# Feed-forward phase on ScalarE: conversion of streamed weight units split into two steps, and reordered against the rounding of the gated activations

A Trainium2 kernel in raw Bass, reviewed for correctness before it was run.

## The reference

~~~python
import numpy as np
import jax
import jax.numpy as jnp
def _softmax(x, axis=-1):
    return jax.nn.softmax(x, axis=axis)
def _gelu(x):
    return jax.nn.gelu(x, approximate=True)
def _silu(x):
    return jax.nn.silu(x)
def _sigmoid(x):
    return jax.nn.sigmoid(x)
def _layernorm(x, axis=-1, eps=1e-05):
    m = jnp.mean(x, axis=axis, keepdims=True)
    v = jnp.var(x, axis=axis, keepdims=True)
    return (x - m) / jnp.sqrt(v + eps)
def _scatter_add(tgt, idx, src, axis=0):
    return tgt.at[idx].add(src)
def _segment_sum(src, seg, n):
    return jax.ops.segment_sum(src, seg, n)
kernel_name = 'mk_decoder_postln_d1_seqx_r8_524810'
def setup_inputs(seed: int=0):
    np.random.seed(seed)
    _w = jnp.asarray
    def _rec_inputs():
        import jax
        import jax.numpy as jnp
        _rk = jax.random.key(seed)
        x = -0.0003929 + 0.9999 * jax.random.normal(jax.random.fold_in(_rk, 1), (8, 128, 512), jnp.float32)
        _lenS = 128 - jax.random.randint(jax.random.fold_in(_rk, 7), (8,), 0, max(1, 128 // 4) + 1, jnp.int32)
        _lenS2 = 128 - jax.random.randint(jax.random.fold_in(_rk, 8), (8,), 0, max(1, 128 // 4) + 1, jnp.int32)
        _ctx_4096P = jax.random.normal(jax.random.fold_in(_rk, 11), (8, 16, 512), jnp.float32)
        _ctx_4096c = jax.random.dirichlet(jax.random.fold_in(_rk, 511), 0.3 * jnp.ones((16,), jnp.float32), (8, 128))
        _ctx_4096t = jnp.einsum('bsk,bkd->bsd', _ctx_4096c, _ctx_4096P)
        _ctx_4096t = _ctx_4096t * jax.lax.rsqrt(jnp.mean(jnp.square(_ctx_4096t)) + 1e-12) * 0.953939
        ctx_4096 = 2.81802e-05 + 1.00001 * (_ctx_4096t + 0.3 * jax.random.normal(jax.random.fold_in(_rk, 611), (8, 128, 512), jnp.float32))
        pos_BxS2 = jnp.broadcast_to(jnp.arange(128, dtype=jnp.int32), (8, 128))
        _validS = jnp.arange(128)[None, :] < _lenS[:, None]
        _validS2 = jnp.arange(128)[None, :] < _lenS2[:, None]
        _causal = jnp.tril(jnp.ones((128, 128), dtype=bool))
        mask_BxSxS2_ik0 = jnp.where(jnp.broadcast_to(_validS2[:, None, :], (8, 128, 128)), 0, 1).astype(jnp.int32)
        return (x, ctx_4096, pos_BxS2, mask_BxSxS2_ik0)
    x, ctx_4096, pos_BxS2, mask_BxSxS2_ik0 = _rec_inputs()
    def _L0_attn_setup():
        import jax, jax.numpy as jnp
        import numpy as np
        BATCH, SEQ, HIDDEN = (2, 512, 512)
        HEADS, HEAD_DIM, BLOCK = (32, 128, 32)
        LAYER_IDX, N_LAYERS = (1, 32)
        EPS = 1e-05
        def _decays():
            base = 1.0 / 2.0 ** (8.0 / HEADS)
            exponent = jnp.arange(HEADS, dtype=jnp.float32) + 1.0
            factor = 1.0 - LAYER_IDX / (N_LAYERS - 1 + 1e-05) + 1e-05
            slope = (base ** exponent * factor)[:, None, None]
            r = jnp.arange(BLOCK, dtype=jnp.float32) + 1.0
            q_decay = jnp.exp(-slope * r[:, None])
            k_decay = jnp.exp(-slope * (BLOCK - r)[:, None])
            diff = r[:, None] - r[None, :]
            diag = slope[None] * diff[None, None]
            diag = jnp.where(diag >= 0, -diag, -jnp.inf)
            diag_decay = jnp.exp(diag)
            block_decay = jnp.exp(-slope * BLOCK)
            return (q_decay, k_decay, diag_decay, block_decay)
        key = jax.random.key(seed)
        ks = jax.random.split(key, 5)
        s = 0.02
        return {'hidden_states': jax.random.normal(ks[0], (BATCH, SEQ, HIDDEN), jnp.float32), 'qkv_w': jax.random.normal(ks[1], (3 * HEADS * HEAD_DIM, HIDDEN), jnp.float32) * s, 'out_w': jax.random.normal(ks[2], (HIDDEN, HEADS * HEAD_DIM), jnp.float32) * s, 'gate_w': jax.random.normal(ks[3], (HEADS * HEAD_DIM, HIDDEN), jnp.float32) * s, 'norm_w': jnp.ones((HEADS * HEAD_DIM,), jnp.float32)}
    _L0_attn_all = _L0_attn_setup()
    _L0_attn_in = {k: v for k, v in _L0_attn_all.items() if k in ('qkv_w', 'out_w', 'gate_w', 'norm_w')}
    del _L0_attn_all
    def _L0_xattn_setup():
        import jax, jax.numpy as jnp
        import numpy as np
        B, S, E = (2, 256, 512)
        H, KVH, D = (32, 8, 128)
        GROUPS = H // KVH
        MAX_POS = 512
        ROPE_THETA = 10000.0
        def _rope_tables(max_pos, dim, theta):
            inv_freq = 1.0 / theta ** (jnp.arange(0, dim, 2, dtype=jnp.float32) / dim)
            t = jnp.arange(max_pos, dtype=jnp.float32)
            freqs = jnp.einsum('i,j->ij', t, inv_freq)
            emb = jnp.concatenate([freqs, freqs], axis=-1)
            return (jnp.cos(emb), jnp.sin(emb))
        def _rotate_half(x):
            x1, x2 = (x[..., :x.shape[-1] // 2], x[..., x.shape[-1] // 2:])
            return jnp.concatenate([-x2, x1], axis=-1)
        key = jax.random.key(seed)
        ks = jax.random.split(key, 8)
        scale_w = 1.0 / np.sqrt(E)
        query = jax.random.normal(ks[0], (B, S, E), dtype=jnp.float32)
        k_in = jax.random.normal(ks[1], (B, S, E), dtype=jnp.float32)
        v_in = jax.random.normal(ks[2], (B, S, E), dtype=jnp.float32)
        position_ids = jnp.broadcast_to(jnp.arange(S, dtype=jnp.int64), (B, S))
        src_mask = jnp.tril(jnp.ones((S, S), dtype=jnp.int32))
        src_mask = jnp.broadcast_to(src_mask, (B, S, S))
        Wq = jax.random.normal(ks[3], (E, H * D), dtype=jnp.float32) * scale_w
        Wk = jax.random.normal(ks[4], (E, KVH * D), dtype=jnp.float32) * scale_w
        Wv = jax.random.normal(ks[5], (E, KVH * D), dtype=jnp.float32) * scale_w
        Wo = jax.random.normal(ks[6], (H * D, E), dtype=jnp.float32) * scale_w
        return {'query': query, 'key': k_in, 'value': v_in, 'position_ids': position_ids, 'src_mask': src_mask, 'Wq': Wq, 'Wk': Wk, 'Wv': Wv, 'Wo': Wo}
    _L0_xattn_all = _L0_xattn_setup()
    _L0_xattn_in = {k: v for k, v in _L0_xattn_all.items() if k in ('Wq', 'Wk', 'Wv', 'Wo')}
    del _L0_xattn_all
    def _L0_ffn_setup():
        import jax, jax.numpy as jnp
        import numpy as np
        DIM = 512
        HIDDEN = 1376
        B, S = (4, 256)
        def _qlinear(x, w_int, scale):
            w = w_int.astype(x.dtype) * scale
            return jnp.einsum('bsd,hd->bsh', x, w)
        key = jax.random.key(seed)
        k_x, k_g, k_u, k_d = jax.random.split(key, 4)
        x = jax.random.normal(k_x, (B, S, DIM), dtype=jnp.float32)
        w_gate = jax.random.randint(k_g, (HIDDEN, DIM), -127, 128, dtype=jnp.int32)
        w_up = jax.random.randint(k_u, (HIDDEN, DIM), -127, 128, dtype=jnp.int32)
        w_down = jax.random.randint(k_d, (DIM, HIDDEN), -127, 128, dtype=jnp.int32)
        scale_gate = jnp.float32(0.01)
        scale_up = jnp.float32(0.01)
        scale_down = jnp.float32(0.01)
        return {'x': x, 'w_gate': w_gate, 'w_up': w_up, 'w_down': w_down, 'scale_gate': scale_gate, 'scale_up': scale_up, 'scale_down': scale_down}
    _L0_ffn_all = _L0_ffn_setup()
    _L0_ffn_in = {k: v for k, v in _L0_ffn_all.items() if k in ('w_gate', 'w_up', 'w_down', 'scale_gate', 'scale_up', 'scale_down')}
    del _L0_ffn_all
    return {'x': x, 'ctx_4096': ctx_4096, 'pos_BxS2': pos_BxS2, 'mask_BxSxS2_ik0': mask_BxSxS2_ik0, 'L0_attn_qkv_w': _L0_attn_in['qkv_w'], 'L0_attn_out_w': _L0_attn_in['out_w'], 'L0_attn_gate_w': _L0_attn_in['gate_w'], 'L0_attn_norm_w': _L0_attn_in['norm_w'], 'L0_xattn_Wq': _L0_xattn_in['Wq'], 'L0_xattn_Wk': _L0_xattn_in['Wk'], 'L0_xattn_Wv': _L0_xattn_in['Wv'], 'L0_xattn_Wo': _L0_xattn_in['Wo'], 'L0_ffn_w_gate': _L0_ffn_in['w_gate'], 'L0_ffn_w_up': _L0_ffn_in['w_up'], 'L0_ffn_w_down': _L0_ffn_in['w_down'], 'L0_ffn_scale_gate': _L0_ffn_in['scale_gate'], 'L0_ffn_scale_up': _L0_ffn_in['scale_up'], 'L0_ffn_scale_down': _L0_ffn_in['scale_down']}
def reference(x, ctx_4096, pos_BxS2, mask_BxSxS2_ik0, L0_attn_qkv_w, L0_attn_out_w, L0_attn_gate_w, L0_attn_norm_w, L0_xattn_Wq, L0_xattn_Wk, L0_xattn_Wv, L0_xattn_Wo, L0_ffn_w_gate, L0_ffn_w_up, L0_ffn_w_down, L0_ffn_scale_gate, L0_ffn_scale_up, L0_ffn_scale_down):
    import jax
    import jax.numpy as jnp
    def _L0_attn_ref(hidden_states, qkv_w, out_w, gate_w, norm_w):
        import jax, jax.numpy as jnp
        import numpy as np
        BATCH, SEQ, HIDDEN = (2, 512, 512)
        HEADS, HEAD_DIM, BLOCK = (32, 128, 32)
        LAYER_IDX, N_LAYERS = (1, 32)
        EPS = 1e-05
        def _decays():
            base = 1.0 / 2.0 ** (8.0 / HEADS)
            exponent = jnp.arange(HEADS, dtype=jnp.float32) + 1.0
            factor = 1.0 - LAYER_IDX / (N_LAYERS - 1 + 1e-05) + 1e-05
            slope = (base ** exponent * factor)[:, None, None]
            r = jnp.arange(BLOCK, dtype=jnp.float32) + 1.0
            q_decay = jnp.exp(-slope * r[:, None])
            k_decay = jnp.exp(-slope * (BLOCK - r)[:, None])
            diff = r[:, None] - r[None, :]
            diag = slope[None] * diff[None, None]
            diag = jnp.where(diag >= 0, -diag, -jnp.inf)
            diag_decay = jnp.exp(diag)
            block_decay = jnp.exp(-slope * BLOCK)
            return (q_decay, k_decay, diag_decay, block_decay)
        b, s, _ = hidden_states.shape
        h, d, bs = (HEADS, HEAD_DIM, BLOCK)
        nb = s // bs
        q_decay, k_decay, diag_decay, block_decay = _decays()
        qkv = jax.nn.silu(hidden_states @ qkv_w.T)
        qkv = qkv.reshape(b, s, h, 3, d)
        q = jnp.moveaxis(qkv[:, :, :, 0], 2, 1)
        k = jnp.moveaxis(qkv[:, :, :, 1], 2, 1)
        v = jnp.moveaxis(qkv[:, :, :, 2], 2, 1)
        def to_blocks(x):
            return jnp.moveaxis(x.reshape(b, h, nb, bs, d), 2, 0)
        qb, kb, vb = (to_blocks(q), to_blocks(k), to_blocks(v))
        def step(kv, blk):
            cq, ck, cv = blk
            scores = jnp.einsum('bhnd,bhmd->bhnm', cq, ck) * diag_decay
            intra = jnp.einsum('bhnm,bhmd->bhnd', scores, cv)
            inter = jnp.einsum('bhnd,bhde->bhne', cq * q_decay, kv)
            kv_next = kv * block_decay + jnp.einsum('bhnd,bhne->bhde', ck * k_decay, cv)
            return (kv_next, intra + inter)
        kv0 = jnp.zeros((b, h, d, d), hidden_states.dtype)
        _, out_blocks = jax.lax.scan(step, kv0, (qb, kb, vb))
        attn = jnp.moveaxis(out_blocks, 0, 2)
        attn = attn.reshape(b, h, s, d).transpose(0, 2, 1, 3).reshape(b, s, h * d)
        xf = attn.astype(jnp.float32)
        xf = xf * jax.lax.rsqrt(jnp.mean(xf * xf, axis=-1, keepdims=True) + EPS)
        normed = norm_w * xf.astype(attn.dtype)
        gate = jax.nn.sigmoid(hidden_states @ gate_w.T)
        return gate * normed @ out_w.T
    def _L0_xattn_ref(query, key, value, position_ids, src_mask, Wq, Wk, Wv, Wo):
        import jax, jax.numpy as jnp
        import numpy as np
        B, S, E = (2, 256, 512)
        H, KVH, D = (32, 8, 128)
        GROUPS = H // KVH
        MAX_POS = 512
        ROPE_THETA = 10000.0
        def _rope_tables(max_pos, dim, theta):
            inv_freq = 1.0 / theta ** (jnp.arange(0, dim, 2, dtype=jnp.float32) / dim)
            t = jnp.arange(max_pos, dtype=jnp.float32)
            freqs = jnp.einsum('i,j->ij', t, inv_freq)
            emb = jnp.concatenate([freqs, freqs], axis=-1)
            return (jnp.cos(emb), jnp.sin(emb))
        def _rotate_half(x):
            x1, x2 = (x[..., :x.shape[-1] // 2], x[..., x.shape[-1] // 2:])
            return jnp.concatenate([-x2, x1], axis=-1)
        nb, q_len, _ = query.shape
        q = (query @ Wq).reshape(nb, q_len, H, D).transpose(0, 2, 1, 3)
        k = (key @ Wk).reshape(nb, q_len, KVH, D).transpose(0, 2, 1, 3)
        v = (value @ Wv).reshape(nb, q_len, KVH, D).transpose(0, 2, 1, 3)
        cos_t, sin_t = _rope_tables(MAX_POS, D, ROPE_THETA)
        cos = cos_t[position_ids][:, None]
        sin = sin_t[position_ids][:, None]
        q = q * cos + _rotate_half(q) * sin
        k = k * cos + _rotate_half(k) * sin
        k = jnp.repeat(k, GROUPS, axis=1)
        v = jnp.repeat(v, GROUPS, axis=1)
        scores = jnp.einsum('bhqd,bhkd->bhqk', q, k) / jnp.sqrt(jnp.float32(D))
        mask = src_mask[:, None]
        scores = jnp.where(mask == 0, jnp.float32(-1000000000.0), scores)
        attn = jax.nn.softmax(scores, axis=-1)
        x = jnp.einsum('bhqk,bhkd->bhqd', attn, v)
        x = x.transpose(0, 2, 1, 3).reshape(nb, q_len, H * D)
        return x @ Wo
    def _L0_ffn_ref(x, w_gate, w_up, w_down, scale_gate, scale_up, scale_down):
        import jax, jax.numpy as jnp
        import numpy as np
        DIM = 512
        HIDDEN = 1376
        B, S = (4, 256)
        def _qlinear(x, w_int, scale):
            w = w_int.astype(x.dtype) * scale
            return jnp.einsum('bsd,hd->bsh', x, w)
        x_gate = _qlinear(x, w_gate, scale_gate)
        x_up = _qlinear(x, w_up, scale_up)
        x_mid = jax.nn.silu(x_gate) * x_up
        x_out = _qlinear(x_mid, w_down, scale_down)
        return x_out
    x = _layernorm(x + _L0_attn_ref(x, L0_attn_qkv_w, L0_attn_out_w, L0_attn_gate_w, L0_attn_norm_w), axis=-1)
    x = _layernorm(x + _L0_xattn_ref(x, ctx_4096, ctx_4096, pos_BxS2, mask_BxSxS2_ik0, L0_xattn_Wq, L0_xattn_Wk, L0_xattn_Wv, L0_xattn_Wo), axis=-1)
    x = _layernorm(x + _L0_ffn_ref(x, L0_ffn_w_gate, L0_ffn_w_up, L0_ffn_w_down, L0_ffn_scale_gate, L0_ffn_scale_up, L0_ffn_scale_down), axis=-1)
    return x
_drawn_inputs = setup_inputs
def setup_inputs(seed=0):
    import zlib
    import numpy as np
    out = dict(_drawn_inputs(seed))
    spreads = {'L0_attn_norm_w': (1.0, 0.2)}
    factors = {}
    for name, (base, spread) in spreads.items():
        noise = np.random.default_rng([zlib.crc32(name.encode()), seed]).standard_normal(out[name].shape)
        drawn = base * np.exp(spread * noise) if base else spread * noise
        out[name] = jnp.asarray(drawn.astype(out[name].dtype))
    for name, factor in factors.items():
        out[name] = (out[name] * factor).astype(out[name].dtype)
    return out
~~~

## The kernel before

This version passed the check below.

Parts that the change does not touch are left out, as marked.

~~~python
import numpy as np
import concourse.bass as bass
from concourse import mybir
FP32 = mybir.dt.float32
FP32R = mybir.dt.float32r
INT32 = mybir.dt.int32
ALU = mybir.AluOpType
ACT = mybir.ActivationFunctionType
AX = mybir.AxisListType
P = 128
BATCH, SEQ, DIM = 8, 128, 512
TOK = BATCH * SEQ
KC = DIM // P
HEADS = 32
PAIRS = HEADS // 2
KV_HEADS = 8
GROUP = HEADS // KV_HEADS
HIDDEN = 1376
HCHUNKS = -(-HIDDEN // P)
POSITIONS = 512
ROPE_THETA = 10000.0
LN_EPS = 1e-5
RMS_EPS = 1e-5
SM_SCALE = float(1.0 / np.sqrt(np.float32(P)))
MASKED = float(-1e9 * np.sqrt(np.float32(P)))
UNMASKED = 3.0e38
HALF = TOK // 2
X_PARTS = (slice(0, 2 * P), slice(2 * P, HALF), slice(HALF, TOK))
RING = 5
RING_F = 3
EXACT = 2048.0
UNITS_PAIR, JOBS_PAIR = 10, 12
U_FRONT0, U_LOOP_A = 0, 4
J_FRONT0 = 0
J_TABLES = J_FRONT0 + 4
J_LOOP_A = J_TABLES + 2
J_OUTS_A = J_LOOP_A + JOBS_PAIR * (PAIRS - 1) + 4
U_B = U_LOOP_A + UNITS_PAIR * (PAIRS - 1) + 6
J_K0 = J_OUTS_A + 4
J_V0, J_Q0, J_Q1, J_T0, J_Q2, J_T1 = (J_K0 + n for n in range(1, 7))
J_LOOP_B = J_T1 + 1
UNITS_KV, JOBS_KV = 10, 18
U_LOOP_B = U_B + 5
ROPES_KV, R_LOOP_B = 5, 4
HALVED_KV, H_LOOP_B = 6, 5
J_LAST_B = J_LOOP_B + JOBS_KV * (KV_HEADS - 1)
J_TAIL_B = J_LAST_B + 7
U_F = U_LOOP_B + UNITS_KV * (KV_HEADS - 1) + 5
J_F0 = J_TAIL_B + 4
J_LOOP_F = J_F0 + 2
UNITS_F, JOBS_F = 3, 4
J_TAIL_F = J_LOOP_F + JOBS_F * (HCHUNKS - 2)
J_OUTS_F = J_TAIL_F + 2
HALVED_JOBS = H_LOOP_B + HALVED_KV * (KV_HEADS - 1) + 1 + 1
UF_LOOP = 2
UF_TOTAL = UF_LOOP + UNITS_F * (HCHUNKS - 1) + 1
SCAN = UF_TOTAL * DIM // PAIRS
# ... lines 58 to 61 left out
def build(nc, x_t, x_rows, ctx_t, pos, mask, weights, ffn_weights, ffn_scan, ffn_scales, norm_w, decay, rope_table,
# ... lines 63 to 139 left out
    proj = [nc.alloc_psum_tensor(f"proj{s}", [P, TOK], FP32) for s in range(2)]
    ps_s = nc.alloc_psum_tensor("ps_s", [P, TOK], FP32)
    ps_o = nc.alloc_psum_tensor("ps_o", [P, TOK], FP32)
# ... lines 143 to 153 left out
    raw_in = [sem(f"raw_in{s}") for s in range(RING)]
    rawf_in = [sem(f"rawf_in{s}") for s in range(RING_F)]
    stored = sem("stored")
    w_hi_done = sem("w_hi_done")
# ... lines 158 to 227 left out
    with nc.Block() as block:
        @block.sync
        def _(sp):
# ... lines 231 to 265 left out
            sp.wait_ge(w_lo_done, U_F)
            for m in range(RING_F):
                sp.dma_start(ffn_i[:, m, :], ffn_weights[m, :, :]).then_inc(rawf_in[m], 16)
            with sp.Fori(1, UF_TOTAL // RING_F) as r:
                for s in range(RING_F):
                    sp.wait_ge(w_lo_done, r * RING_F + (U_F - RING_F + s + 1))
                    sp.dma_start(ffn_i[:, s, :], ffn_weights[bass.ds(r * RING_F + s, 1), :, :].squeeze(0))\
                        .then_inc(rawf_in[s], 16)
            for c in range(BATCH):
# ... lines 275 to 278 left out
        def _(pool):
# ... lines 280 to 310 left out
            with pool.Fori(U_LOOP_B // RING, U_F // RING) as r:
                for s in range(RING):
                    lo_of_unit(r * RING + s, s)
            with pool.Fori(0, UF_TOTAL // RING_F) as r:
                for s in range(RING_F):
                    lo_of_unit(r * RING_F + (U_F + s), s)
        @block.scalar
        def _(act):
# ... lines 319 to 356 left out
            def square(h):
                act.wait_ge(pv_done, h + 1)
                act.wait_ge(sq_sum_done, h + 1)
                nc.scalar.activation(squares[:, :], ps_o[:, :], ACT.Square).then_inc(squares_done, 1)
            def y_hi_of(h, hd, before):
                act.wait_ge(y_done, h + 1)
                if before is not None:
                    wait_job(act, before)
                nc.scalar.activation(y_hi[:, hd, :], y_raw[:, :], ACT.Copy).then_inc(y_hi_done, 1)
            def back(i, last=False):
# ... lines 367 to 399 left out
            pair_unit(0, 3)
            silu_head(k_sb, one_job(J_FRONT0 + 3), None)
            pair_unit(0, 4)
            for n, dst in enumerate((cos_t, sin_t)):
                s, _, m = one_job(J_TABLES + n)
                wait_job(act, m)
                nc.scalar.activation(dst[:, :], proj[s][:, :], ACT.Copy).then_inc(evacuated[s], 1)
            for k in range(KC):
                act.wait_ge(ctx_in[k], 16)
                nc.scalar.activation(ctx_hi[:, k, :], ctx_raw[:, k, :], ACT.Copy).then_inc(in_hi_done, 1)
            def pair(i):
                back(i)
                jb = [job(J_LOOP_A, JOBS_PAIR, i, j) for j in range(JOBS_PAIR)]
                silu_v(jb[4], 0, i * 2 + 2)
                silu_v(jb[5], 1, None)
                pair_unit(i, 9)
                pair_unit(i, 10)
                silu_head(q_sb, jb[6], i * 2 + 2)
                pair_unit(i, 11)
                silu_head(k_sb, jb[7], None)
                pair_unit(i, 12)
                wait_job(act, jb[11][2])
                pair_unit(i, 13)
                pair_unit(i, 14)
            pair(0)
            with act.Fori(1, PAIRS - 1) as i:
                pair(i)
            back(PAIRS - 1, True)
            def sqrt_var(n, cols):
                act.wait_ge(var_done, n + 1)
                nc.scalar.activation(std[:, cols], var_e[:, cols], ACT.Sqrt).then_inc(std_done, 1)
            sqrt_var(0, slice(0, BATCH))
            wait_all_out(act, J_OUTS_A)
            act.wait_ge(rms_done, 1)
            for c in range(4, BATCH):
                nc.scalar.activation(acc[:, c, :], acc[:, c, :], ACT.Copy, scale=rms_inv[:, c:c + 1])\
                    .then_inc(acc_scaled, 1)
            wait_job(act, J_K0 - 1)
            pair_unit(PAIRS - 1, 9)
            pair_unit(PAIRS - 1, 10)
            def normalise_batches(n, cols, batches):
                sqrt_var(n + 1, cols)
                act.wait_ge(shift_done, n + 1)
                for c in batches:
                    nc.scalar.activation(acc[:, c, :], acc[:, c, :], ACT.Identity, scale=rstd[:, c:c + 1],
                                         bias=shift[:, c:c + 1]).then_inc(normed_act, 1)
            def turned_hi(ln, c2):
                act.wait_ge(turned, 4 * ln + c2 + 1)
                for c in range(2):
                    tok = slice((2 * c2 + c) * P, (2 * c2 + c + 1) * P)
                    last = nc.scalar.activation(xt_hi[:, :, tok], turned_view((ps_s, ps_o)[c2 % 2], c), ACT.Copy)
                last.then_inc(turned_hi_done, 1)
            def copy_vt_first(f, jb, free):
                act.wait_ge(first_half, f + 1)
                if free is not None:
                    act.wait_ge(vt_turned, free)
                nc.scalar.activation(vt[:, half(0)], proj[jb[0]][:, half(0)], ACT.Copy)
            def copy_vt_second(jb):
                wait_job(act, jb[2])
                nc.scalar.activation(vt[:, half(1)], proj[jb[0]][:, half(1)], ACT.Copy).then_inc(evacuated[jb[0]], 1)
            def copy_v(i):
                act.wait_ge(vt_turned, i + 1)
                nc.scalar.activation(vx[:, :, :], bank_view(ps_o, P), ACT.Copy).then_inc(v_ready, 1)
            def swap_first(f, jb, free):
                act.wait_ge(first_half, f + 1)
                if free is not None:
                    act.wait_ge(sin_done, free)
                swap(jb, half(0))
            def swap_second(jb):
                wait_job(act, jb[2])
                swap(jb, half(1))
            def swap(jb, tok):
                nc.scalar.activation(swapped[0:64, tok], proj[jb[0]][64:128, tok], ACT.Copy)
                nc.scalar.activation(swapped[64:128, tok], proj[jb[0]][0:64, tok], ACT.Copy).then_inc(swap_done, 1)
            def exps(h):
                act.wait_ge(neg_max_done, h + 1)
                for b in range(BATCH):
                    last = nc.scalar.activation(pb[:, b, :], pb[:, b, :], ACT.Exp, bias=neg_max[:, b:b + 1],
                                                scale=SM_SCALE, accum_out=row_sum[:, b:b + 1])
                last.then_inc(exp_done, 1)
            def y_hi_cross(h, hd, before):
                act.wait_ge(pv_done, h + (HEADS + 1))
                if before is not None:
                    wait_job(act, before)
                nc.scalar.activation(y_hi[:, hd, :], ps_o[:, :], ACT.Copy).then_inc(y_hi_done, 1)
            def copy_pt(h, jb):
                wait_job(act, jb[2])
                act.wait_ge(pv_done, h + HEADS)
                nc.scalar.activation(pt[:, :, :], bank_view(proj[jb[0]], P), ACT.Copy)\
                    .then_inc(evacuated[jb[0]], 1)
            act.wait_ge(y_lo_done, HEADS)
            act.wait_ge(sq_sum_done, HEADS + 1)
            normalise_batches(0, four(0), (2, 3))
            swap_first(0, one_job(J_K0), None)
            swap_second(one_job(J_K0))
            turned_hi(0, 0)
            turned_hi(0, 1)
            normalise_batches(1, four(1), (6, 7))
            copy_vt_first(1, one_job(J_V0), None)
            copy_vt_second(one_job(J_V0))
            kv_unit(0, 0)
            kv_unit(0, 1)
            turned_hi(0, 2)
            turned_hi(0, 3)
            swap_first(2, one_job(J_Q0), 1)
            swap_second(one_job(J_Q0))
            kv_unit(0, 2)
            copy_v(0)
            act.preload_act_table(ACT.Exp)
            swap_first(3, one_job(J_Q1), 2)
            exps(0)
            swap_second(one_job(J_Q1))
            kv_unit(0, 3)
            copy_pt(0, one_job(J_T0))
            exps(1)
            swap_first(4, one_job(J_Q2), 3)
            swap_second(one_job(J_Q2))
            kv_unit(0, 4)
            y_hi_cross(0, 0, None)
            copy_pt(1, one_job(J_T1))
            def heads_2_3(i, last):
                g = i * GROUP
                r = at(R_LOOP_B, ROPES_KV, i, 0)
                jb = [job(J_LOOP_B, JOBS_KV, i, j) for j in range(9)]
                q3, kn, t2, q0, o3, t3 = (jb[0], None, jb[1], None, jb[6], jb[5]) if last else \
                    (jb[0], jb[1], jb[2], jb[3], jb[7], jb[8])
                f = at(H_LOOP_B, HALVED_KV, i, 0)
                swap_first(f, q3, r)
                exps(g + 2)
                swap_second(q3)
                if not last:
                    kv_unit(i, 5)
                y_hi_cross(g + 1, 1, None)
                if not last:
                    swap_first(f + 1, kn, r + 1)
                    swap_second(kn)
                    kv_unit(i, 6)
                copy_pt(g + 2, t2)
                if not last:
                    swap_first(f + 2, q0, r + 2)
                exps(g + 3)
                if not last:
                    swap_second(q0)
                    kv_unit(i, 7)
                if last:
                    copy_pt(g + 3, t3)
                y_hi_cross(g + 2, 0, o3[2])
                if not last:
                    kv_unit(i, 8)
                    kv_unit(i, 9)
                    copy_pt(g + 3, t3)
            with act.Fori(0, KV_HEADS - 1) as i:
                heads_2_3(i, False)
                g = i * GROUP
                r = at(R_LOOP_B, ROPES_KV, i, 3)
                jb = [job(J_LOOP_B, JOBS_KV, i, j) for j in range(JOBS_KV)]
                f = at(H_LOOP_B, HALVED_KV, i, 3)
                swap_first(f, jb[9], r)
                exps(g + 4)
                swap_second(jb[9])
                kv_unit(i, 10)
                y_hi_cross(g + 3, 1, None)
                copy_vt_first(f + 1, jb[10], i + 1)
                copy_vt_second(jb[10])
                kv_unit(i, 11)
                copy_pt(g + 4, jb[11])
                copy_v(i + 1)
                swap_first(f + 2, jb[12], r + 1)
                exps(g + 5)
                swap_second(jb[12])
                kv_unit(i, 12)
                y_hi_cross(g + 4, 0, jb[16][2])
                kv_unit(i, 13)
                kv_unit(i, 14)
                copy_pt(g + 5, jb[17])
            heads_2_3(KV_HEADS - 1, True)
            act.wait_ge(early_pv_done, 2)
            nc.scalar.activation(y_hi[:, 1, half(0)], ps_s[:, half(0)], ACT.Copy).then_inc(early_y_hi_done, 1)
            act.wait_ge(pv_done, 2 * HEADS)
            nc.scalar.activation(y_hi[:, 1, half(1)], ps_s[:, half(1)], ACT.Copy).then_inc(y_hi_done, 1)
            def ffn_unit(i, j):
                n = UF_LOOP + j
                s = n % RING_F
                act.wait_ge(rawf_in[s], i * 16 + 16 * (n // RING_F + 1))
                nc.scalar.activation(raw[:, s, :], raw[:, s, :].bitcast(INT32), ACT.Copy).then_inc(w_float_done, 1)
                act.wait_ge(w_float_done, i * UNITS_F + (n + 1))
                nc.scalar.activation(w_hi[:, s, :], raw[:, s, :], ACT.Copy).then_inc(w_hi_done, 1)
            def silu_gate(jb, free):
                wait_job(act, jb[2])
                if free is not None:
                    wait_out_of_slot(act, free)
                nc.scalar.activation(g_act[:, :], proj[jb[0]][:, :], ACT.Silu, scale=scales[:, 0:1])\
                    .then_inc(evacuated[jb[0]], 1)
            def mid_hi(jb, before):
                wait_out_of_slot(act, jb)
                wait_job(act, before)
                nc.scalar.activation(y_hi[:, 0, :], mid[:, :], ACT.Copy).then_inc(y_hi_done, 1)
            wait_job(act, J_TAIL_B - 1)
            act.wait_ge(small_in, 32)
            ffn_unit(0, -2)
            ffn_unit(0, -1)
            normalise_batches(2, four(0), (2, 3))
            turned_hi(1, 0)
            turned_hi(1, 1)
            normalise_batches(3, four(1), (6, 7))
            turned_hi(1, 2)
            turned_hi(1, 3)
            ffn_unit(0, 0)
            silu_gate(one_job(J_F0), None)
            ffn_unit(0, 1)
            mid_hi(one_job(J_F0 + 1), J_F0 - 1)
            ffn_unit(0, 2)
            def chunk(i):
                jb = [job(J_LOOP_F, JOBS_F, i, j) for j in range(-2, JOBS_F)]
                up_before, gate_job, up_job, down_last = jb[0], jb[2], jb[4], jb[5]
                if isinstance(i, int) and i == 0:
                    up_before = one_job(J_F0 + 1)
                silu_gate(gate_job, up_before)
                ffn_unit(i, 3)
                wait_job(act, up_job[2])
                ffn_unit(i, 4)
                mid_hi(up_job, down_last[2])
                ffn_unit(i, 5)
            chunk(0)
            with act.Fori(1, HCHUNKS - 2) as i:
                chunk(i)
            silu_gate(one_job(J_TAIL_F), job(J_LOOP_F, JOBS_F, HCHUNKS - 2, -2))
            ffn_unit(HCHUNKS - 2, 3)
            act.wait_ge(early_y_done, 2)
            nc.scalar.activation(y_hi[:, 1, half(0)], mid[:, half(0)], ACT.Copy).then_inc(early_y_hi_done, 1)
            wait_out_of_slot(act, one_job(J_TAIL_F + 1))
            nc.scalar.activation(y_hi[:, 1, half(1)], mid[:, half(1)], ACT.Copy).then_inc(y_hi_done, 1)
            normalise_batches(4, four(0), (2, 3))
            normalise_batches(5, four(1), (6, 7))
        @block.vector
        def _(dve):
            steps = [0]
            def link(ins):
                steps[0] += 1
                ins.then_inc(dve_step, 1)
                dve.wait_ge(dve_step, steps[0])
            for n, part in enumerate(X_PARTS):
                for k in range(KC):
                    dve.wait_ge(in_hi_done, n * KC + k + 1)
                    nc.vector.tensor_tensor(xt_lo[:, k, part], x_raw[:, k, part], xt_hi[:, k, part].bitcast(FP32),
                                            ALU.subtract).then_inc(in_lo_done, 1)
            dve.wait_ge(pos_in, 16)
            link(nc.vector.tensor_scalar(pos_wrap[:, :], pos_i[:, :], 0.0, float(POSITIONS), ALU.is_lt, ALU.mult))
            link(nc.vector.tensor_tensor(pos_f[:, :], pos_i[:, :], pos_wrap[:, :], ALU.add))
            link(nc.vector.tensor_scalar(pos_f[:, :], pos_f[:, :], 0.0, float(POSITIONS - 1), ALU.max, ALU.min))
            dve.wait_ge(tables_in, 32)
            for c in range(4):
                nc.vector.tensor_scalar(onehot[:, c, :], pos_f[:, :], iota[:, c:c + 1], None, ALU.is_equal)\
                    .then_inc(onehot_done, 1)
            dve.wait_ge(table_hi_done, 1)
            nc.vector.tensor_tensor(table_lo[:, :, :], table[:, :, :], table_hi[:, :, :].bitcast(FP32), ALU.subtract)\
                .then_inc(table_lo_done, 1)
            dve.wait_ge(mask_in, 16)
            link(nc.vector.tensor_scalar(mask_tmp[:, :, :], mask_i[:, :, :], 0.0, MASKED, ALU.is_equal, ALU.mult))
            link(nc.vector.tensor_scalar(cap[:, :, :], mask_i[:, :, :], 0.0, UNMASKED, ALU.not_equal, ALU.mult))
            link(nc.vector.tensor_tensor(cap[:, :, :], cap[:, :, :], mask_tmp[:, :, :], ALU.add))
            wait_job(dve, J_TABLES + 1)
            dve.wait_ge(decay_in, 16)
            dve.wait_ge(small_in, 32)
            def decayed(h, free):
                dve.wait_ge(scores_done, h + 1)
                if free is not None:
                    dve.wait_ge(pv_done, free)
                nc.vector.tensor_tensor(probs[:, :, :], bank_view(ps_s, P),
                                        decay_sb[:, bass.ds(h, 1), :].broadcast_to([P, BATCH, P]),
                                        ALU.mult).then_inc(probs_done, 1)
            def finish_gate(jb):
                wait_out_of_slot(dve, jb)
                nc.vector.tensor_scalar(gate[:, :], gate[:, :], 0.5, 0.5, ALU.mult, ALU.add).then_inc(gate_done, 1)
            def gated(h, free):
                dve.wait_ge(squares_done, h + 1)
                dve.wait_ge(gate_done, h + 1)
                if free is not None:
                    dve.wait_ge(y_lo_done, free)
                nc.vector.scalar_tensor_tensor(out=y_raw[:, :], in0=ps_o[:, :], scalar=nw[:, bass.ds(h, 1)],
                                               in1=gate[:, :], op0=ALU.mult, op1=ALU.mult).then_inc(y_done, 1)
            def y_lo_of(h, hd):
                dve.wait_ge(y_hi_done, h + 1)
                nc.vector.tensor_tensor(y_lo[:, hd, :], y_raw[:, :], y_hi[:, hd, :].bitcast(FP32), ALU.subtract)\
                    .then_inc(y_lo_done, 1)
            def add_out(c, jb):
                wait_job(dve, jb[2])
                nc.vector.tensor_tensor(acc[:, 2 * c:2 * c + 2, :], acc[:, 2 * c:2 * c + 2, :],
                                        bank_view(proj[jb[0]], DIM), ALU.add).then_inc(evacuated[jb[0]], 1)
            def back(i, last=False):
                free = None if isinstance(i, int) and i == 0 else i * 2
                decayed(i * 2, free)
                dve.wait_ge(scan_in, i * 16 + 16)
                for n, op in enumerate((ALU.max, ALU.min)):
                    nc.vector.tensor_reduce(extremes[:, n, bass.ds(i, 1)], scan[:, :], AX.X, op).then_inc(scanned, 1)
                finish_gate(job(J_LOOP_A, JOBS_PAIR, i, 2))
                decayed(i * 2 + 1, i * 2 + 1)
                gated(i * 2, free)
                y_lo_of(i * 2, 0)
                finish_gate(job(J_LOOP_A, JOBS_PAIR, i, 3))
                if not last:
                    gated(i * 2 + 1, i * 2 + 1)
                    y_lo_of(i * 2 + 1, 1)
                    return
                dve.wait_ge(gate_done, HEADS)
                dve.wait_ge(y_lo_done, HEADS - 1)
                for h, there, done in ((0, early_pv_done, early_y_done), (1, pv_done, y_done)):
                    dve.wait_ge(there, HEADS if h else 1)
                    nc.vector.scalar_tensor_tensor(out=y_raw[:, half(h)], in0=ps_o[:, half(h)],
                                                   scalar=nw[:, HEADS - 1:HEADS], in1=gate[:, half(h)],
                                                   op0=ALU.mult, op1=ALU.mult).then_inc(done, 1)
                for h, there, done in ((0, early_y_hi_done, early_y_lo_done), (1, y_hi_done, y_lo_done)):
                    dve.wait_ge(there, HEADS if h else 1)
                    nc.vector.tensor_tensor(y_lo[:, 1, half(h)], y_raw[:, half(h)],
                                            y_hi[:, 1, half(h)].bitcast(FP32), ALU.subtract).then_inc(done, 1)
            back(0)
            for k in range(KC):
                dve.wait_ge(in_hi_done, len(X_PARTS) * KC + k + 1)
                nc.vector.tensor_tensor(ctx_lo[:, k, :], ctx_raw[:, k, :], ctx_hi[:, k, :].bitcast(FP32), ALU.subtract)\
                    .then_inc(in_lo_done, 1)
            dve.wait_ge(in_lo_done, (len(X_PARTS) + 1) * KC)
            nc.vector.memset(acc[:, :, :], 0.0).then_inc(acc_zeroed, 1)
            dve.wait_ge(acc_zeroed, 1)
            for c in range(4):
                add_out(c, one_job(J_LOOP_A + 8 + c))
            with dve.Fori(1, PAIRS - 1) as i:
                back(i)
                for c in range(4):
                    add_out(c, job(J_LOOP_A, JOBS_PAIR, i, 8 + c))
            back(PAIRS - 1, True)
            def rsqrt(dst, cols, n):
                dve.wait_ge(std_done, n + 1)
                link(nc.vector.reciprocal(dst[:, cols], std[:, cols]))
                link(nc.vector.tensor_tensor(newton[:, cols], dst[:, cols], dst[:, cols], ALU.mult))
                link(nc.vector.tensor_tensor(newton[:, cols], newton[:, cols], var_e[:, cols], ALU.mult))
                link(nc.vector.tensor_scalar(newton[:, cols], newton[:, cols], -0.5, 1.5, ALU.mult, ALU.add))
                return nc.vector.tensor_tensor(dst[:, cols], dst[:, cols], newton[:, cols], ALU.mult)
            def ln_stats(batches, jb=None):
                if jb is not None:
                    wait_out_of_slot(dve, jb)
                for c in batches:
                    last = nc.vector.bn_stats(stats[:, c, :], acc[:, c, :])
                link(last)
            def normalise_batches(n, mine, cols):
                for c in range(cols.start, cols.stop):
                    last = nc.vector.bn_aggr(mean_var[:, c, :], stats[:, c, :])
                link(last)
                nc.vector.tensor_scalar(var_e[:, cols], mean_var[:, cols, 1], LN_EPS, None, ALU.add)\
                    .then_inc(var_done, 1)
                link(rsqrt(rstd, cols, n + 1))
                nc.vector.scalar_tensor_tensor(out=shift[:, cols], in0=mean_var[:, cols, 0], scalar=-1.0,
                                               in1=rstd[:, cols], op0=ALU.mult, op1=ALU.mult).then_inc(shift_done, 1)
                for c in mine:
                    nc.vector.tensor_scalar(acc[:, c, :], acc[:, c, :], mean_var[:, c, 0:1], rstd[:, c:c + 1],
                                            ALU.subtract, ALU.mult).then_inc(normed_dve, 1)
            def turned_lo(ln, c2):
                dve.wait_ge(turned_hi_done, 4 * ln + c2 + 1)
                for c in range(2):
                    tok = slice((2 * c2 + c) * P, (2 * c2 + c + 1) * P)
                    last = nc.vector.tensor_tensor(xt_lo[:, :, tok], turned_view((ps_s, ps_o)[c2 % 2], c),
                                                   xt_hi[:, :, tok].bitcast(FP32), ALU.subtract)
                last.then_inc(turned_taken, 1)
            def residual(c2, jb):
                wait_out_of_slot(dve, jb)
                dve.wait_ge(res_in[c2], 16)
                for c in (2 * c2, 2 * c2 + 1):
                    last = nc.vector.scalar_tensor_tensor(out=acc[:, c, :], in0=acc[:, c, :],
                                                          scalar=rms_inv[:, c:c + 1], in1=x_res[:, c, :],
                                                          op0=ALU.mult, op1=ALU.add)
                link(last)
            def add_scaled(c2, jb):
                wait_job(dve, jb[2])
                dve.wait_ge(residual_added, 2 * c2 - 2)
                for n in range(2):
                    c = 2 * c2 + n
                    last = nc.vector.scalar_tensor_tensor(out=acc[:, c, :],
                                                          in0=proj[jb[0]][:, n * DIM:(n + 1) * DIM],
                                                          scalar=rms_inv[:, c:c + 1], in1=acc[:, c, :],
                                                          op0=ALU.mult, op1=ALU.add)
                last.then_inc(evacuated[jb[0]], 1)
            dve.wait_ge(scanned, 2 * PAIRS)
            nc.vector.tensor_reduce(widest[:, 0:1], extremes[:, 0, :], AX.X, ALU.max)
            link(nc.vector.tensor_reduce(widest[:, 1:2], extremes[:, 1, :], AX.X, ALU.min))
            link(nc.vector.scalar_tensor_tensor(out=widest[:, 2:3], in0=widest[:, 1:2], scalar=-1.0,
                                                in1=widest[:, 0:1], op0=ALU.mult, op1=ALU.max))
            nc.vector.tensor_scalar(wide[:, :], widest[:, 2:3], EXACT, None, ALU.is_gt).then_inc(wide_done, 1)
            outs = [one_job(J_OUTS_A + c) for c in range(4)]
            add_out(0, outs[0])
            dve.wait_ge(ms_done, 1)
            nc.vector.tensor_scalar(var_e[:, :], ps_o[:, 0:BATCH], 1.0 / (HEADS * P), RMS_EPS, ALU.mult, ALU.add)\
                .then_inc(var_done, 1)
            nc.vector.tensor_copy(wide_parts[:, :], ps_o[0:1, BATCH:BATCH + 1]).then_inc(wide_known, 1)
            rsqrt(rms_inv, slice(0, BATCH), 0).then_inc(rms_done, 1)
            dve.wait_ge(rms_done, 1)
            add_out(1, outs[1])
            residual(0, outs[0])
            ln_stats((0, 1))
            residual(1, outs[1])
            add_scaled(2, outs[2])
            ln_stats((2, 3))
            normalise_batches(0, (0, 1), four(0))
            add_scaled(3, outs[3])
            ln_stats((4, 5), outs[2])
# ... lines 803 to 935 left out
            def add_down(c, jb):
                wait_job(dve, jb[2])
                add_product(c, proj[jb[0]]).then_inc(evacuated[jb[0]], 1)
            def gate_up(c, gate_job, up_job):
                wait_out_of_slot(dve, gate_job)
                wait_job(dve, up_job[2])
                dve.wait_ge(y_lo_done, c + 2 * HEADS)
                scaled_by(1, mid[:, :], proj[up_job[0]][:, :], g_act[:, :], ALU.mult)\
                    .then_inc(evacuated[up_job[0]], 1)
            def mid_lo(c):
                dve.wait_ge(y_hi_done, c + (2 * HEADS + 1))
                nc.vector.tensor_tensor(y_lo[:, 0, :], mid[:, :], y_hi[:, 0, :].bitcast(FP32), ALU.subtract)\
                    .then_inc(y_lo_done, 1)
            gate_up(0, one_job(J_F0), one_job(J_F0 + 1))
            mid_lo(0)
            with dve.Fori(0, HCHUNKS - 2) as i:
# ... lines 952 to 955 left out
                mid_lo(i + 1)
            gate_job, up_job = one_job(J_TAIL_F), one_job(J_TAIL_F + 1)
            wait_out_of_slot(dve, gate_job)
            dve.wait_ge(y_lo_done, 2 * HEADS + HCHUNKS - 1)
            dve.wait_ge(first_half, HALVED_JOBS)
            scaled_by(1, mid[:, half(0)], proj[up_job[0]][:, half(0)], g_act[:, half(0)], ALU.mult)\
                .then_inc(early_y_done, 1)
            dve.wait_ge(early_y_hi_done, 3)
            nc.vector.tensor_tensor(y_lo[:, 1, half(0)], mid[:, half(0)], y_hi[:, 1, half(0)].bitcast(FP32),
                                    ALU.subtract).then_inc(early_y_lo_done, 1)
            wait_job(dve, up_job[2])
            scaled_by(1, mid[:, half(1)], proj[up_job[0]][:, half(1)], g_act[:, half(1)], ALU.mult)\
                .then_inc(evacuated[up_job[0]], 1)
            dve.wait_ge(y_hi_done, 2 * HEADS + HCHUNKS)
            nc.vector.tensor_tensor(y_lo[:, 1, half(1)], mid[:, half(1)], y_hi[:, 1, half(1)].bitcast(FP32),
# ... lines 971 to 991 left out
        def _(pe):
# ... lines 993 to 1018 left out
            def values(jb, unit, slots, part, first=False):
# ... lines 1020 to 1030 left out
                last.then_inc(jobs_done, 1)
            def output_batch(ps, batch, slots, before, count, w_has_lo=True):
                tok = slice(batch * P, (batch + 1) * P)
                for hd, s in enumerate(slots):
                    last = split_product(ps, (y_hi[:, hd, tok], y_lo[:, hd, tok]), (w_hi[:, s, :], w_lo[:, s, :]),
                                         before + hd, count, (True, w_has_lo))
                return last
            def output(jb, c, unit, slots, heads_ready, early=None, batches=None, w_has_lo=True):
# ... lines 1039 to 1243 left out
            def slot_f(j):
                return (UF_LOOP + j) % RING_F
            def feed_forward(w_has_lo):
                gate_up = [one_job(J_F0), one_job(J_F0 + 1)]
                for c2 in range(4):
                    if c2 == 2:
# ... lines 1250 to 1252 left out
                    for n in range(2):
# ... lines 1254 to 1256 left out
                        if c2 == 3:
                            last.then_inc(jobs_done, 1)
                def sum_down(c2, slots, before):
                    for b in range(2):
                        last = output_batch((ps_s, ps_o)[c2][:, b * DIM:(b + 1) * DIM], 2 * c2 + b, slots, before,
                                            HCHUNKS, w_has_lo)
                    return last
                def chunk(i, before):
                    jb = [job(J_LOOP_F, JOBS_F, i, j) for j in range(JOBS_F)]
                    u = at(U_F + UF_LOOP, UNITS_F, i, 0)
                    channels(jb[0], u, slot_f(0), xt_hi, xt_lo, w_has_lo=w_has_lo)
                    pe.wait_ge(w_lo_done, u + 3)
                    pe.wait_ge(y_lo_done, i + (2 * HEADS + 1))
                    sum_down(0, [slot_f(2)], before)
                    output(jb[1], 2, None, [slot_f(2)], None, w_has_lo=w_has_lo)
                    channels(jb[2], None, slot_f(1), xt_hi, xt_lo, w_has_lo=w_has_lo)
                    sum_down(1, [slot_f(2)], before)
                    output(jb[3], 3, None, [slot_f(2)], None, w_has_lo=w_has_lo)
                chunk(0, 0)
                with pe.Fori(1, HCHUNKS - 2) as i:
                    chunk(i, 1)
                u = U_F + UF_TOTAL
                channels(one_job(J_TAIL_F), u - 4, (UF_TOTAL - 4) % RING_F, xt_hi, xt_lo, w_has_lo=w_has_lo)
                channels(one_job(J_TAIL_F + 1), u - 3, (UF_TOTAL - 3) % RING_F, xt_hi, xt_lo, True, w_has_lo)
                down_slots = [(UF_TOTAL - 2) % RING_F, (UF_TOTAL - 1) % RING_F]
                pe.wait_ge(w_lo_done, u)
                pe.wait_ge(y_lo_done, 2 * HEADS + HCHUNKS - 1)
# ... lines 1284 to 1357 left out
def kernel(**inputs):
# ... lines 1359 to 1363 left out
    arrays = {
# ... lines 1365 to 1373 left out
        "ffn_scales": np.tile(np.stack([a["L0_ffn_scale_gate"], a["L0_ffn_scale_up"], a["L0_ffn_scale_down"]])
# ... lines 1375 to 1382 left out
    args = [nc.dram_tensor(k, v.shape, mybir.dt.from_np(v.dtype), kind="ExternalInput").ap()
            for k, v in arrays.items()]
    out = nc.dram_tensor("out", [BATCH, SEQ, DIM], FP32, kind="ExternalOutput").ap()
# ... lines 1386 to 1389 left out
~~~

## The change

In the feed-forward loop ScalarE turns each integer weight unit into floats and then into its high part, and it also writes the high part of the gated activations. The change splits `ffn_unit` into `ffn_floats` and `ffn_hi`, so that the int-to-float pass of the next down-projection unit runs while TensorE is still finishing the current down projection. Once that job is done, `ffn_hi` releases the weight to GpSimd first and `mid_hi` follows. The wait for the last down job moves from `mid_hi` into `chunk`, and the first `mid_hi` relies on waits that ScalarE has already made.

~~~diff
--- before.py
+++ after.py
@@ -576,24 +576,29 @@
             act.wait_ge(early_pv_done, 2)
             nc.scalar.activation(y_hi[:, 1, half(0)], ps_s[:, half(0)], ACT.Copy).then_inc(early_y_hi_done, 1)
             act.wait_ge(pv_done, 2 * HEADS)
             nc.scalar.activation(y_hi[:, 1, half(1)], ps_s[:, half(1)], ACT.Copy).then_inc(y_hi_done, 1)
-            def ffn_unit(i, j):
+            def ffn_floats(i, j):
                 n = UF_LOOP + j
                 s = n % RING_F
                 act.wait_ge(rawf_in[s], i * 16 + 16 * (n // RING_F + 1))
                 nc.scalar.activation(raw[:, s, :], raw[:, s, :].bitcast(INT32), ACT.Copy).then_inc(w_float_done, 1)
+            def ffn_hi(i, j):
+                n = UF_LOOP + j
+                s = n % RING_F
                 act.wait_ge(w_float_done, i * UNITS_F + (n + 1))
                 nc.scalar.activation(w_hi[:, s, :], raw[:, s, :], ACT.Copy).then_inc(w_hi_done, 1)
+            def ffn_unit(i, j):
+                ffn_floats(i, j)
+                ffn_hi(i, j)
             def silu_gate(jb, free):
                 wait_job(act, jb[2])
                 if free is not None:
                     wait_out_of_slot(act, free)
                 nc.scalar.activation(g_act[:, :], proj[jb[0]][:, :], ACT.Silu, scale=scales[:, 0:1])\
                     .then_inc(evacuated[jb[0]], 1)
-            def mid_hi(jb, before):
+            def mid_hi(jb):
                 wait_out_of_slot(act, jb)
-                wait_job(act, before)
                 nc.scalar.activation(y_hi[:, 0, :], mid[:, :], ACT.Copy).then_inc(y_hi_done, 1)
             wait_job(act, J_TAIL_B - 1)
             act.wait_ge(small_in, 32)
             ffn_unit(0, -2)
@@ -606,9 +611,9 @@
             turned_hi(1, 3)
             ffn_unit(0, 0)
             silu_gate(one_job(J_F0), None)
             ffn_unit(0, 1)
-            mid_hi(one_job(J_F0 + 1), J_F0 - 1)
+            mid_hi(one_job(J_F0 + 1))
             ffn_unit(0, 2)
             def chunk(i):
                 jb = [job(J_LOOP_F, JOBS_F, i, j) for j in range(-2, JOBS_F)]
                 up_before, gate_job, up_job, down_last = jb[0], jb[2], jb[4], jb[5]
@@ -617,10 +622,12 @@
                 silu_gate(gate_job, up_before)
                 ffn_unit(i, 3)
                 wait_job(act, up_job[2])
                 ffn_unit(i, 4)
-                mid_hi(up_job, down_last[2])
-                ffn_unit(i, 5)
+                ffn_floats(i, 5)
+                wait_job(act, down_last[2])
+                ffn_hi(i, 5)
+                mid_hi(up_job)
             chunk(0)
             with act.Fori(1, HCHUNKS - 2) as i:
                 chunk(i)
             silu_gate(one_job(J_TAIL_F), job(J_LOOP_F, JOBS_F, HCHUNKS - 2, -2))
~~~

## The check

The check is the build for the chip, then a run in the instruction-level simulator with its race detector on. The run must end, and the outputs must be finite and agree with the reference within bounds. The ways it can end:

A. it passes
B. a data race: two accesses to the same memory (SBUF, PSUM or DRAM) that nothing orders, a PSUM bank conflict among them
C. a semaphore race: a wait that different increments can meet, or an increment or clear that is not ordered with a wait and can change what the wait sees
D. deadlock or hang: instructions wait on each other for ever, whether the build finds the cycle, the simulator stops, or the run times out
E. NaN or inf turns up in an output or on the way
F. wrong values: finite, but they differ from the reference by more than the check allows
G. a read of memory that was never written or still holds another tile's data, or an access out of bounds
H. the build refuses the kernel: no space, an operand or instruction that the hardware rules do not allow, or a check of the builder such as low-precision accumulation
I. the chip stops the program with an error

## The review, before the run

**Unit and slot map.** Slot is `n % 3` with `n = UF_LOOP + j`. Units 0 and 1 are gate 0 (slot 0) and up 0 (slot 1). Units 2, 3 and 4 are gate 1 (slot 2), up 1 (slot 0) and down 0 (slot 1). `chunk(i)` on ScalarE makes units 5+3i (slot 2), 6+3i (slot 0) and 7+3i (slot 1). TensorE's `chunk(i)` reads gate i+1 in slot 2, up i+1 in slot 0 and down i in slot 1, and its last job is `jb[3]`.

**`w_hi` slot 1.** Down i is read until `jb[3]` ends. `wait_job(act, down_last[2])` stands directly before `ffn_hi(i, 5)`, so the overwrite is ordered. GpSimd's write of `w_lo` slot 1 should follow `w_hi_done`, as before. Safe.

**`raw` slot 1, now written before `down_last`.** TensorE takes its operands from `w_hi` and `w_lo`, never from `raw`. `ffn_floats` waits `rawf_in[s]` at 16i+48 for n = 7. That load was issued only after SP saw `w_lo_done` for unit 4+3i, so GpSimd's reads and ScalarE's earlier read of the slot are over. At i = 8 the threshold is 176, which is 11 loads of 16; slot 1 holds units 1, 4, …, 31, exactly 11. Safe.

**`w_float_done`.** Float passes keep their order. `ffn_hi(i, 5)` waits 3i+8, and units 0 to 7+3i have been converted by then. The last unit, `ffn_unit(9, 3)`, waits 33, equal to `UF_TOTAL`. The same-engine read after write keeps its wait.

**`y_hi[:, 0, :]` in the loop.** TensorE reads the old value until `jb[3]`. `mid_hi` has lost its own job wait, but it stands after `wait_job(act, down_last[2])` on the same engine. `y_lo[:, 0, :]` is covered too, because `mid_lo` waits `y_hi_done`. Counts: 64 after cross attention, 65 after the first `mid_hi`, 66+i after `chunk(i)`. `mid_lo(i + 1)` waits i+66, and the tail waits 75. These agree.

**The dropped `J_F0 - 1` wait deserves the least trust.** The first `mid_hi` overwrites `y_hi[:, 0, :]`, last read by the cross-attention output jobs. ScalarE has already run `silu_gate(one_job(J_F0), None)`, whose `wait_job` covers the later job J_F0. `jobs_done` is raised by TensorE, and the Trainium skill's page "TensorE: Matmul & The Clock Gate" says matmuls complete in program order. J_F0 therefore implies J_F0 − 1. `wait_out_of_slot` on J_F0 + 1 gives a second path through VectorE's `gate_up(0)`. The removed wait was redundant.

**First slot reuse.** `ffn_unit(0, 1)` overwrites gate 0 after J_F0. `ffn_unit(0, 2)` overwrites up 0 after `mid_hi` waited for J_F0 + 1 to leave its slot. Both orders still hold.

**`mid` and `g_act`.** The next `gate_up` waits `y_lo_done`, which follows `mid_lo` and so `mid_hi`. `silu_gate` keeps its `up_before` wait.

**`evacuated` in the later position.** The next increment of the up job's slot is ScalarE's own `silu_gate` in the following chunk. The delayed wait cannot be met by a foreign increment.

**Deadlock.** The only new precondition of `mid_hi` is unit 7+3i. Its load needs `w_lo` of unit 4+3i, which TensorE already needs (`pe.wait_ge(w_lo_done, u + 3)`) to reach `down_last`, and `mid_hi` waited for that job before. The SP loop reaches that load after units 5+3i and 6+3i, which ScalarE has already consumed. The jobs before `down_last` need `silu_gate` and VectorE's evacuations, none of which needs the new `mid_hi`. No cycle.

**The rest.** Operands, dtypes, shapes and arithmetic are unchanged. Both calls of `mid_hi` have the new signature. The bodies of `wait_job` and `lo_of_unit` are not shown; the argument takes them to be used as in the passing version.

Chances: A 95%, B 2%, C 0.5%, D 1%, E 0.3%, F 0.5%, G 0.2%, H 0.4%, I 0.1%.

Forecast: A

## The result

The version passed the check.

## Why

The version passed, and the printed code, taken with the helpers whose bodies are not printed, gives an order for each place that the reorder touched. No failing variant is shown, so each slip named below is not run.

**`w_hi` slot 1, the released down unit.** In the old `chunk`, the job wait inside `mid_hi` did two things. It protected `y_hi[:, 0, :]`, and, because `ffn_unit(i, 5)` came after it on ScalarE, it also protected `w_hi` slot 1.

TensorE reads that slot in `output(jb[3], 3, None, [slot_f(2)], ...)`, where `slot_f(2)` is (2 + 2) % 3 = 1. `ffn_hi(i, 5)` has n = 7 and writes slot 7 % 3 = 1. The new text keeps `wait_job(act, down_last[2])` directly before `ffn_hi(i, 5)`. Moving the whole `ffn_unit(i, 5)` above that wait would have let ScalarE write weights that TensorE still reads.

**`raw` slot 1, the part that did move up.** TensorE's products take `w_hi` and `w_lo`, so `raw` needs no job wait. `ffn_floats(i, 5)` waits for `rawf_in[1]` at 16i + 48.

SP issues that load at r = i + 2, s = 1, after `w_lo_done` reaches U_F + 3i + 5, which covers the previous unit in the slot, 4 + 3i. At i = 8 the wait is 176, which is eleven loads of 16. With `UF_TOTAL` = 33 and three slots, eleven loads are what slot 1 gets.

**The read of the floats.** `ffn_hi` still waits for `w_float_done` at 3i + 8, reached once units 0 to 7 + 3i are converted. The split left the float passes in their old sequence, so the counts did not shift. Converting a later unit ahead of unit 7 + 3i would have let this count be met by the wrong pass.

**`y_hi[:, 0, :]` in the loop.** `mid_hi` has no job wait of its own now, but it follows `wait_job(act, down_last[2])` and `ffn_hi` on the same engine. `wait_out_of_slot(act, jb)` still orders its read of `mid` after VectorE's product. Leaving `mid_hi` at its old position without the wait could have let it overwrite activations that down i still reads.

**The first `mid_hi`.** The dropped wait was for job `J_F0 - 1`. `silu_gate(one_job(J_F0), None)` has already waited for the later job J_F0 on ScalarE. The Trainium skill's page "TensorE: Matmul & The Clock Gate" states that matmuls start and complete in program order, so job J_F0 cannot be finished before job `J_F0 - 1`.

**Counts of `y_hi_done`.** They are unchanged: 65 after the first `mid_hi`, 66 + i after `chunk(i)`, 75 after the tail. They meet the 66 + i of `mid_lo(i + 1)` and the 75 of the tail.

**Deadlock.** In ScalarE's order, `ffn_floats(i, 5)` stands before `mid_hi`. Its load waits for `w_lo` of unit 4 + 3i, which was converted earlier in ScalarE's order and which TensorE needs before `down_last` in any case. So `mid_hi` waits on no new chain that leads back to itself.

The evidence does not settle whether the reorder saves time. The bodies of `wait_job`, `wait_out_of_slot` and `lo_of_unit` are not printed; that they raise and wait on the counts as assumed rests on the pass and on the earlier passing version.

## On a chip

No run on a chip is shown, and whether the earlier release of the down weight shortens the loop there is not run. The code orders the touched accesses by semaphores and by ScalarE's instruction order, not by simulated timing, so nothing shown suggests that a change of timing on a chip would break them.

## The review in hindsight

The forecast of A was right. The step that decided it was to ask what the removed job wait had protected besides `mid_hi`. The review found both buffers, `w_hi` slot 1 and `y_hi[:, 0, :]`, and placed each write after `wait_job(act, down_last[2])`.

It then treated the first `mid_hi` separately, since no explicit wait replaces the dropped one there. It closed that case with the earlier `silu_gate(one_job(J_F0), None)`, plus a second path through VectorE.

A soft place is "GpSimd's write of `w_lo` slot 1 should follow `w_hi_done`, as before". That rests on `lo_of_unit`, whose body is left out, and the review says so. There is no real flaw.

## What to carry to other kernels

When a wait moves out of a helper, list every write that stood behind it in that engine's order, not only the helper's own write. Here one job wait guarded both an activation buffer and a weight slot. When a wait is dropped as redundant, name the remaining wait, ahead of the guarded access on the same engine, that implies it and the rule that makes it do so. When a step is split so that half can run earlier, check which buffer that half writes and recount its semaphore thresholds on the last trip.
